# First version of a raw-Bass pairwise bilinear product kernel: two weight-resident phases, hi/lo float32r matmuls, hand-placed semaphores on five engines

A Trainium2 kernel in raw Bass, reviewed for correctness before it was run.

## The reference

~~~python
import numpy as np
import jax
import jax.numpy as jnp
def _softmax(x, axis=-1):
    return jax.nn.softmax(x, axis=axis)
def _gelu(x):
    return jax.nn.gelu(x, approximate=True)
def _silu(x):
    return jax.nn.silu(x)
def _sigmoid(x):
    return jax.nn.sigmoid(x)
def _layernorm(x, axis=-1, eps=1e-05):
    m = jnp.mean(x, axis=axis, keepdims=True)
    v = jnp.var(x, axis=axis, keepdims=True)
    return (x - m) / jnp.sqrt(v + eps)
def _scatter_add(tgt, idx, src, axis=0):
    return tgt.at[idx].add(src)
def _segment_sum(src, seg, n):
    return jax.ops.segment_sum(src, seg, n)
kernel_name = 'mk_rec_standalone_d1_rec_r8_9c8af6'
def setup_inputs(seed: int=0):
    np.random.seed(seed)
    _w = jnp.asarray
    def _rec_inputs():
        import jax
        import jax.numpy as jnp
        _rk = jax.random.key(seed)
        r_x = -0.000153849 + 1.00027 * jax.random.normal(jax.random.fold_in(_rk, 1), (2048, 24, 128), jnp.float32)
        return r_x
    r_x = _rec_inputs()
    def _L0_rec_setup():
        import jax, jax.numpy as jnp
        import numpy as np
        import itertools
        key = jax.random.key(seed)
        k1, k2 = jax.random.split(key)
        B, F, E = (256, 24, 128)
        P = F * (F - 1) // 2
        x = jax.random.normal(k1, (B, F, E), dtype=jnp.float32)
        W = jax.random.normal(k2, (P, E, E), dtype=jnp.float32) * (1.0 / np.sqrt(E))
        return {'x': x, 'W': W}
    _L0_rec_all = _L0_rec_setup()
    _L0_rec_in = {k: v for k, v in _L0_rec_all.items() if k in ('W',)}
    del _L0_rec_all
    return {'r_x': r_x, 'L0_rec_W': _L0_rec_in['W']}
def reference(r_x, L0_rec_W):
    import jax
    import jax.numpy as jnp
    def _L0_rec_ref(x, W):
        import jax, jax.numpy as jnp
        import numpy as np
        import itertools
        F = x.shape[1]
        pairs = np.array(list(itertools.combinations(range(F), 2)), dtype=np.int32)
        pi, pj = (pairs[:, 0], pairs[:, 1])
        xi = x[:, pi, :]
        xj = x[:, pj, :]
        p = jnp.einsum('bpe,pef->bpf', xi, W) * xj
        return p
    y = _L0_rec_ref(r_x, L0_rec_W)
    return y
_drawn_inputs = setup_inputs
def setup_inputs(seed=0):
    import zlib
    import numpy as np
    out = dict(_drawn_inputs(seed))
    spreads = {}
    factors = {}
    for name, (base, spread) in spreads.items():
        noise = np.random.default_rng([zlib.crc32(name.encode()), seed]).standard_normal(out[name].shape)
        drawn = base * np.exp(spread * noise) if base else spread * noise
        out[name] = jnp.asarray(drawn.astype(out[name].dtype))
    for name, factor in factors.items():
        out[name] = (out[name] * factor).astype(out[name].dtype)
    return out
~~~

## The kernel

A first version; none has passed the check yet.

The kernel computes every pair product `(x_i @ W_ij) * x_j` for 24 fields. It keeps half of the pair weights in SBUF at a time and runs all 16 batch tiles against each half. GpSimd splits x into a float32r high part and remainder, TensorE transposes both, and three float32r matmul terms per run (hi·hi, hi·lo, lo·hi) recover near-fp32 accuracy. VectorE multiplies each PSUM piece by `x_j`, and SP streams finished pieces out through six slots. The second half of the weights is loaded and split during the last tile of the first phase.

~~~python
import concourse.bass as bass
from concourse import mybir
from contextlib import ExitStack
P = 128
BANK_PAIRS = 4
PIECE_BANKS = 3
PIECE = BANK_PAIRS * PIECE_BANKS
UNIT_ROWS = 2
OUT_SLOTS = 6
class Phase:
    def __init__(self, first, last, fields, first_tile, tiles, units_before, chunks_before):
        self.rows = list(range(first, last))
        self.first_pair = sum(fields - 1 - i for i in range(first))
        pairs = [(i, j) for i in self.rows for j in range(i + 1, fields)]
        self.pairs = len(pairs)
        self.pieces = -(-self.pairs // PIECE)
        self.units = -(-len(self.rows) // UNIT_ROWS)
        self.first_tile, self.tiles = first_tile, tiles
        self.units_before, self.chunks_before = units_before, chunks_before
        assert self.pieces % OUT_SLOTS == 0 and self.units % 2 == 0
        self.runs = []
        for p in range(self.pieces):
            part, runs = pairs[p * PIECE:(p + 1) * PIECE], []
            for at, (i, j) in enumerate(part):
                if runs and runs[-1][0] == i:
                    runs[-1][2] += 1
                else:
                    runs.append([i, j, 1, at])
            self.runs.append(runs)
    def unit_rows(self, u):
        return self.rows[u * UNIT_ROWS:(u + 1) * UNIT_ROWS]
    def unit_of(self, i):
        return (i - self.rows[0]) // UNIT_ROWS
    def piece_pairs(self, p):
        return min(PIECE, self.pairs - p * PIECE)
    def units_starting(self, p):
        return [self.unit_of(i) for i, j, _, _ in self.runs[p]
                if j == i + 1 and i == self.unit_rows(self.unit_of(i))[0]]
    def slot_uses(self, t, u):
        return self.units_before // 2 + (t - self.first_tile) * (self.units // 2) + u // 2
def pair_products_kernel(nc, x, w, out):
    f32, f32r = mybir.dt.float32, mybir.dt.float32r
    ALU = mybir.AluOpType
    B, F, E = x.shape
    TILES = B // P
    CUT = 7
    ph0 = Phase(0, CUT, F, 0, TILES, 0, 0)
    ph1 = Phase(CUT, F - 1, F, TILES, TILES, TILES * ph0.units, ph0.pieces)
    assert ph0.pieces == ph1.pieces and TILES % 2 == 0 and E == P
    PIECES = ph0.pieces
    W_PAIRS = max(ph0.pairs, ph1.pairs)
    GROUP_USES = PIECES // 2
    SLOT_USES = PIECES // OUT_SLOTS
    x_v = x.rearrange("(t p) f e -> t p (f e)", p=P)
    w_v = w.rearrange("q e f -> e q f")
    out_v = out.rearrange("(t p) q f -> t p (q f)", p=P)
    with ExitStack() as ctx:
        def sb(name, shape, dt):
            return ctx.enter_context(nc.sbuf_tensor(name, shape, dt))
        def ps(name, shape):
            return ctx.enter_context(nc.psum_tensor(name, shape, f32))
        def sem(name):
            return ctx.enter_context(nc.semaphore(name))
        w_hi = sb("w_hi", [P, W_PAIRS * E], f32r)
        w_lo = sb("w_lo", [P, W_PAIRS * E], f32r)
        w_raw = [sb(f"w_raw{i}", [P, PIECE * E], f32) for i in range(2)]
        x_sb = [sb(f"x_sb{i}", [P, F * E], f32) for i in range(2)]
        x_split = [sb(f"x_split{i}", [P, UNIT_ROWS, 2, E], f32) for i in range(2)]
        xT = [sb(f"xT{i}", [P, UNIT_ROWS, 2, P], f32r) for i in range(2)]
        out_sb = [sb(f"out_sb{i}", [P, PIECE * E], f32) for i in range(OUT_SLOTS)]
        ident = sb("ident", [P, P], f32)
        ones = sb("ones", [P, UNIT_ROWS, E], f32)
        prod_ps = [ps(f"prod_ps{i}", [P, PIECE * E]) for i in range(2)]
        xT_ps = [ps(f"xT_ps{i}", [P, UNIT_ROWS, 2, P]) for i in range(2)]
        ident_zero = sem("ident_zero")
        ident_ready = sem("ident_ready")
        ones_ready = sem("ones_ready")
        x_loaded = [sem(f"x_loaded{i}") for i in range(2)]
        w_loaded = [sem(f"w_loaded{i}") for i in range(2)]
        w_hi_ready = sem("w_hi_ready")
        w_ready = sem("w_ready")
        x_hi_ready = sem("x_hi_ready")
        x_split_ready = [sem(f"x_split_ready{i}") for i in range(2)]
        transposed = [sem(f"transposed{i}") for i in range(2)]
        xT_ready = [sem(f"xT_ready{i}") for i in range(2)]
        prod_ready = sem("prod_ready")
        piece_done = [sem(f"piece_done{i}") for i in range(2)]
        out_sent = [sem(f"out_sent{i}") for i in range(OUT_SLOTS)]
        block = ctx.enter_context(nc.Block())
        @block.sync
        def _(sp):
            def load_x(ph, t, buf):
                cols = slice(ph.rows[0] * E, F * E)
                sp.dma_start(x_sb[buf][:, cols], x_v[t - ph.first_tile, :, cols]).then_inc(x_loaded[buf], 16)
            def load_w(ph, c):
                q, n = c * PIECE, ph.piece_pairs(c)
                k = ph.chunks_before + c
                if k >= 2:
                    sp.wait_ge(w_ready, k - 1)
                sp.dma_start(w_raw[k % 2][:, 0:n * E].rearrange("e (q f) -> e q f", f=E),
                             w_v[:, ph.first_pair + q:ph.first_pair + q + n, :]).then_inc(w_loaded[k % 2], 16)
            def send_piece(ph, t, p):
                n = ph.piece_pairs(p) * E
                c0 = (ph.first_pair + p * PIECE) * E
                sp.wait_ge(piece_done[p % 2], t * GROUP_USES + p // 2 + 1)
                sp.dma_start(out_v[t - ph.first_tile, :, c0:c0 + n],
                             out_sb[p % OUT_SLOTS][:, 0:n]).then_inc(out_sent[p % OUT_SLOTS], 16)
            def send_tile(ph, t):
                for p in range(PIECES):
                    send_piece(ph, t, p)
            def send_tile_and_load_w(ph, t, w_ph):
                for p in range(PIECES):
                    if p + 2 < w_ph.pieces:
                        load_w(w_ph, p + 2)
                    send_piece(ph, t, p)
            load_w(ph0, 0)
            load_x(ph0, 0, 0)
            load_w(ph0, 1)
            load_x(ph0, 1, 1)
            send_tile_and_load_w(ph0, 0, ph0)
            with sp.Fori(0, TILES // 2 - 1) as i:
                load_x(ph0, 2 * i + 2, 0)
                send_tile(ph0, 2 * i + 1)
                load_x(ph0, 2 * i + 3, 1)
                send_tile(ph0, 2 * i + 2)
            load_x(ph1, TILES, 0)
            load_w(ph1, 0)
            load_w(ph1, 1)
            send_tile_and_load_w(ph0, TILES - 1, ph1)
            with sp.Fori(TILES // 2, TILES - 1) as i:
                load_x(ph1, 2 * i + 1, 1)
                send_tile(ph1, 2 * i)
                load_x(ph1, 2 * i + 2, 0)
                send_tile(ph1, 2 * i + 1)
            load_x(ph1, 2 * TILES - 1, 1)
            send_tile(ph1, 2 * TILES - 2)
            send_tile(ph1, 2 * TILES - 1)
            for s in range(OUT_SLOTS):
                sp.wait_ge(out_sent[s], 2 * TILES * SLOT_USES * 16)
        @block.gpsimd
        def _(pool):
            nc.gpsimd.memset(ident[:], 0.0).then_inc(ident_zero, 1)
            nc.gpsimd.memset(ones[:], 1.0).then_inc(ones_ready, 1)
            pool.wait_ge(ident_zero, 1)
            nc.gpsimd.affine_select(out=ident[:], in_=ident[:], compare_op=ALU.not_equal, fill=1.0, base=0,
                                    pattern=[[-1, P]], channel_multiplier=1).then_inc(ident_ready, 1)
            pool.wait_ge(ones_ready, 1)
            def split_x(ph, t, buf, loads):
                pool.wait_ge(x_loaded[buf], loads * 16)
                for u in range(ph.units):
                    s, rows = u % 2, ph.unit_rows(u)
                    n = len(rows)
                    raw = x_sb[buf][:, rows[0] * E:(rows[0] + n) * E].rearrange("p (r e) -> p r e", e=E)
                    hi, lo = (x_split[s][:, 0:n, h, :].bitcast(f32r) for h in range(2))
                    pool.wait_ge(transposed[s], ph.slot_uses(t, u))
                    nc.gpsimd.tensor_tensor(hi, raw, ones[:, 0:n, :], ALU.mult).then_inc(x_hi_ready, 1)
                    pool.wait_ge(x_hi_ready, ph.units_before + (t - ph.first_tile) * ph.units + u + 1)
                    nc.gpsimd.tensor_tensor(lo, raw, x_split[s][:, 0:n, 0, :], ALU.subtract).then_inc(x_split_ready[s], 1)
            for ph in (ph0, ph1):
                with pool.Fori(ph.first_tile // 2, (ph.first_tile + TILES) // 2) as i:
                    split_x(ph, 2 * i, 0, i + 1)
                    split_x(ph, 2 * i + 1, 1, i + 1)
        @block.tensor
        def _(pe):
            def transpose_unit(ph, t, u):
                s = u % 2
                pe.wait_ge(x_split_ready[s], ph.slot_uses(t, u) + 1)
                for r in range(len(ph.unit_rows(u))):
                    for h in range(2):
                        last = nc.tensor.transpose(xT_ps[s][:, r, h, :], x_split[s][:, r, h, :], ident[:])
                last.then_inc(transposed[s], 1)
            def piece_products(ph, t, p, next_unit):
                prods = prod_ps[p % 2]
                pe.wait_ge(w_ready, ph.chunks_before + p + 1)
                pe.wait_ge(piece_done[p % 2], t * GROUP_USES + p // 2)
                starting = ph.units_starting(p)
                for i, j, n, at in ph.runs[p]:
                    u = ph.unit_of(i)
                    s, r = u % 2, (i - ph.rows[0]) % UNIT_ROWS
                    if u in starting and j == i + 1 and r == 0:
                        next_unit(u)
                        pe.wait_ge(xT_ready[s], ph.slot_uses(t, u) + 1)
                    cuts = [at] + [k for k in range(0, PIECE, BANK_PAIRS) if at < k < at + n] + [at + n]
                    parts = list(zip(cuts, cuts[1:]))
                    for h, w_parts in ((0, (w_hi, w_lo)), (1, (w_hi,))):
                        for a, b in parts:
                            for wt in w_parts:
                                last = nc.tensor.matmul(
                                    prods[:, a * E:b * E], xT[s][:, r, h, :],
                                    wt[:, (p * PIECE + a) * E:(p * PIECE + b) * E],
                                    start=(h == 0 and wt is w_hi), stop=(h == 1),
                                    skip_group_check=True)
                last.then_inc(prod_ready, 1)
            def tile_products(ph, t, following):
                def next_unit(u):
                    if u + 1 < ph.units:
                        transpose_unit(ph, t, u + 1)
                    elif following:
                        transpose_unit(following, t + 1, 0)
                for p in range(PIECES):
                    piece_products(ph, t, p, next_unit)
            pe.wait_ge(ident_ready, 1)
            transpose_unit(ph0, 0, 0)
            with pe.Fori(0, TILES - 1) as t:
                tile_products(ph0, t, ph0)
            tile_products(ph0, TILES - 1, ph1)
            with pe.Fori(TILES, 2 * TILES - 1) as t:
                tile_products(ph1, t, ph1)
            tile_products(ph1, 2 * TILES - 1, None)
        @block.scalar
        def _(act):
            def copy_transposed(ph, t, u):
                s, n = u % 2, len(ph.unit_rows(u))
                act.wait_ge(transposed[s], ph.slot_uses(t, u) + 1)
                nc.scalar.copy(xT[s][:, 0:n, :, :], xT_ps[s][:, 0:n, :, :]).then_inc(xT_ready[s], 1)
            def round_w(ph, c):
                k, n = ph.chunks_before + c, ph.piece_pairs(c) * E
                act.wait_ge(w_loaded[k % 2], (k // 2 + 1) * 16)
                nc.scalar.copy(w_hi[:, c * PIECE * E:c * PIECE * E + n], w_raw[k % 2][:, 0:n]).then_inc(w_hi_ready, 1)
            round_w(ph0, 0)
            copy_transposed(ph0, 0, 0)
            for p in range(PIECES):
                if p + 1 < PIECES:
                    round_w(ph0, p + 1)
                for u in ph0.units_starting(p):
                    if u + 1 < ph0.units:
                        copy_transposed(ph0, 0, u + 1)
            with act.Fori(1, TILES - 1) as t:
                for u in range(ph0.units):
                    copy_transposed(ph0, t, u)
            copy_transposed(ph0, TILES - 1, 0)
            for p in range(PIECES):
                for u in ph0.units_starting(p):
                    if u + 1 < ph0.units:
                        copy_transposed(ph0, TILES - 1, u + 1)
                act.wait_ge(prod_ready, (TILES - 1) * PIECES + p + 1)
                round_w(ph1, p)
            with act.Fori(TILES, 2 * TILES) as t:
                for u in range(ph1.units):
                    copy_transposed(ph1, t, u)
        @block.vector
        def _(dve):
            def split_w(ph, c):
                k, n = ph.chunks_before + c, ph.piece_pairs(c) * E
                cols = slice(c * PIECE * E, c * PIECE * E + n)
                dve.wait_ge(w_hi_ready, k + 1)
                nc.vector.tensor_tensor(w_lo[:, cols], w_raw[k % 2][:, 0:n], w_hi[:, cols].bitcast(f32),
                                        ALU.subtract).then_inc(w_ready, 1)
            def scale_piece(ph, t, buf, p):
                slot = p % OUT_SLOTS
                dve.wait_ge(prod_ready, t * PIECES + p + 1)
                dve.wait_ge(out_sent[slot], (t * SLOT_USES + p // OUT_SLOTS) * 16)
                for i, j, n, at in ph.runs[p]:
                    last = nc.vector.tensor_tensor(out_sb[slot][:, at * E:(at + n) * E],
                                                   prod_ps[p % 2][:, at * E:(at + n) * E],
                                                   x_sb[buf][:, j * E:(j + n) * E], ALU.mult)
                last.then_inc(piece_done[p % 2], 1)
            def scale_tile(ph, t, buf, loads):
                dve.wait_ge(x_loaded[buf], loads * 16)
                for p in range(PIECES):
                    scale_piece(ph, t, buf, p)
            split_w(ph0, 0)
            dve.wait_ge(x_loaded[0], 16)
            for p in range(PIECES):
                if p + 1 < PIECES:
                    split_w(ph0, p + 1)
                scale_piece(ph0, 0, 0, p)
            with dve.Fori(0, TILES // 2 - 1) as i:
                scale_tile(ph0, 2 * i + 1, 1, i + 1)
                scale_tile(ph0, 2 * i + 2, 0, i + 2)
            dve.wait_ge(x_loaded[1], TILES // 2 * 16)
            for p in range(PIECES):
                scale_piece(ph0, TILES - 1, 1, p)
                split_w(ph1, p)
            with dve.Fori(TILES // 2, TILES) as i:
                scale_tile(ph1, 2 * i, 0, i + 1)
                scale_tile(ph1, 2 * i + 1, 1, i + 1)
def kernel(r_x, L0_rec_W):
    import numpy as np
    import concourse.bacc as bacc
    from concourse.bass_utils import run_bass_kernel_spmd
    nc = bacc.Bacc("TRN2", target_bir_lowering=False, num_devices=1, dynamic_dma_scratch_size=1024)
    x, w = np.ascontiguousarray(r_x), np.ascontiguousarray(L0_rec_W)
    f32 = mybir.dt.float32
    x_d = nc.dram_tensor("x_dram", x.shape, f32, kind="ExternalInput").ap()
    w_d = nc.dram_tensor("w_dram", w.shape, f32, kind="ExternalInput").ap()
    out_d = nc.dram_tensor("out_dram", (x.shape[0], w.shape[0], w.shape[2]), f32, kind="ExternalOutput").ap()
    pair_products_kernel(nc, x_d, w_d, out_d)
    r = run_bass_kernel_spmd(nc, [{"x_dram": x, "w_dram": w}], core_ids=[0])
    return r.results[0]["out_dram"]
~~~

## The check

The check is the build for the chip, then a run in the instruction-level simulator with its race detector on. The run must end, and the outputs must be finite and agree with the reference within bounds. The ways it can end:

A. it passes
B. a data race: two accesses to the same memory (SBUF, PSUM or DRAM) that nothing orders, a PSUM bank conflict among them
C. a semaphore race: a wait that different increments can meet, or an increment or clear that is not ordered with a wait and can change what the wait sees
D. deadlock or hang: instructions wait on each other for ever, whether the build finds the cycle, the simulator stops, or the run times out
E. NaN or inf turns up in an output or on the way
F. wrong values: finite, but they differ from the reference by more than the check allows
G. a read of memory that was never written or still holds another tile's data, or an access out of bounds
H. the build refuses the kernel: no space, an operand or instruction that the hardware rules do not allow, or a check of the builder such as low-precision accumulation
I. the chip stops the program with an error

## The review, before the run

**Geometry.** `CUT = 7` gives 140 and 136 pairs, so both phases have 12 pieces, the last of 8 and 4 pairs. Units are 4 (the last with one row) and 8, both even. `GROUP_USES` is 6 and `SLOT_USES` is 2. `first_pair` of phase 1 is 140, and the pair order matches `itertools.combinations`.

**Space.** SBUF bytes per partition:
- `w_hi` and `w_lo`: 143360
- `w_raw`: 12288
- `x_sb`: 24576
- `x_split` and `xT`: 8192
- `out_sb`: 36864
- `ident` and `ones`: 1536

The sum is 226816. With 1024 of DMA scratch it is 227840, against 229376 on the Trainium skill's SBUF page. It fits with about 1,400 bytes spare, provided the scratch argument shrinks the usual 16 KiB reserve. PSUM uses 3+3+1+1 banks, exactly eight, all bank-aligned.

**prod_ps.** PE waits `piece_done[p % 2]` for `t * GROUP_USES + p // 2`, so piece p-2 has been read. DVE waits `prod_ready` for `t * PIECES + p + 1`. The two engines stay in different banks.

**Accumulation flags.** A start clears the written bits of the whole bank (the Trainium skill's PSUM page). Parts are cut at multiples of four pairs, so the parts of one run lie in different banks. Each run finishes all three terms before the next run starts in a shared bank. No open sum loses its bits, and no matmul exceeds 512 columns.

**xT_ps and xT.** Unit u+1 is transposed at the start of unit u. PE waited for `xT_ready` of unit u-1 earlier, so ACT has left that bank. The transposes follow the last matmul of unit u-1 in PE order, so `transposed` also protects `xT[s]` from ACT. `slot_uses` is 32 at the start of phase 1, equal to 16 tiles × 2.

**x_split.** Pool waits `transposed[s]` before rewriting. It waits on `x_hi_ready` between hi and lo, which the eight cores need. The phase 1 base of 64 matches 16 × 4.

**x_sb.** The load of tile t+2 follows `send_tile(t)`, whose last waits imply DVE finished. Through PE, they also imply Pool finished reading tile t. Load counts are t//2+1 in every waiter. Phase 1 reads only fields from 7 up, which are loaded.

**Weights.** `load_w` waits `w_ready` for k-1, so chunk k-2 has left `w_raw`. In the last phase 0 tile, ACT waits for `prod_ready` of piece p before overwriting `w_hi` chunk p. DVE overwrites `w_lo` only after scaling that piece. PE waits for 12+p+1 in phase 1.

**Output slots.** DVE waits `(t * SLOT_USES + p // OUT_SLOTS) * 16`, so each semaphore has one DMA in flight. The final wait of 1024 equals 64 sends × 16.

**Deadlock.**
- Tile 0: `load_w(p+2)` needs only split p, and DVE does split p+1 before scaling piece p.
- Phase change: ACT copies unit u+1 before waiting for piece p's products. PE needs it only when that unit starts. Chunk 14+p waits on split p, whose own chunk was issued two iterations earlier.
- PE's early transpose of tile t+1 needs a load issued before `send_tile(t)`.

No cycle appears.

**Loops.** Tile coverage is 0, 1–14, 15, 16–31 on ACT. SP, PE, DVE and Pool also cover 0–31 once each.

**Numerics and reads.** hi is written through a float32r view, so it is rounded, and the remainder is taken from the rounded value. Only lo·lo is dropped. Matmul operands are all written as float32r. Every column read was written: the one-row unit copies only `0:n`, and short pieces send only n pairs.

**Least trust.** The builder's limits deserve the least trust: the SBUF margin of about 1,400 bytes, the float32r views written by GpSimd, and register expressions in waits inside `Fori`.

A 73%, B 4%, C 2%, D 4%, E 1%, F 4%, G 2%, H 9%, I 1%

Forecast: A

## The result

The version passed the check.

## Why

The version passed. No earlier try and no run with a part left out is shown, so the reasons come from the code, and every slip below is not run.

**Product banks.** Each `prod_ps` buffer is three banks, used by alternate pieces. PE waits `pe.wait_ge(piece_done[p % 2], t * GROUP_USES + p // 2)`, which counts exactly the earlier pieces of that parity. DVE waits `t * PIECES + p + 1` on `prod_ready`. A count one lower on PE would let a start matmul run in banks that DVE is still reading.

**Accumulation in shared banks.** In piece 1 (pairs 12 to 23), row 0 takes places 0 to 10 and row 1 takes place 11. The third bank, places 8 to 11, therefore holds two groups. A start clears the written bits of the whole bank. It does no harm, because row 0 has had all three of its terms before row 1 starts. With the term loop outside the run loop, row 1's start would fall between row 0's terms, and row 0's next term would overwrite its sum: finite, wrong values. The cuts at multiples of `BANK_PAIRS` keep each matmul in one bank and at most 512 columns.

**Transposed x.** PE transposes unit u+1 at the start of unit u. It has by then waited for `xT_ready` of unit u-1, so ACT has left that `xT_ps` bank. The transposes come after unit u-1's matmuls in PE order, so `transposed` also tells ACT that `xT[s]` is free. This needs slots to alternate across tile borders, which the even unit counts give (4 and 8, asserted). An odd count would put a tile's last unit and the next tile's first unit in one slot.

**The hi and lo split on GpSimd.** The remainder reads what the previous Pool instruction wrote. `pool.wait_ge(x_hi_ready, ...)` stands between them with a count that rises by one per unit: 4 per tile for 16 tiles, then on from 64.

**Weight change during tile 15.** ACT overwrites chunk p of `w_hi` only after `act.wait_ge(prod_ready, (TILES - 1) * PIECES + p + 1)`, the last product that reads the old chunk. DVE overwrites `w_lo` after scaling the same piece. PE's phase 1 wait starts at 13 on `w_ready`, so it cannot take old weights for new ones. Without ACT's wait, `round_w` could write weights still in use.

**DMA semaphores.** Every output slot, x buffer and raw weight buffer has its own semaphore, with one transfer in flight. The output wait rises to 63 × 16 and ends at 64 × 16 = 1024.

**Space.** Tensors take 226816 bytes per partition of 229376. If `dynamic_dma_scratch_size=1024` counts bytes per partition, it leaves about 1,400 bytes. With a 16 KiB reserve only about 212,800 would remain, and the tensors would not fit.

**What is not settled.** The pass shows that the build took the allocation and the float32r views and that the values were within bounds. It does not show the error margin, nor whether all three product terms were needed.

## On a chip

The shrunken DMA scratch should not matter on a chip, since every DMA is issued from `sp`, and the Trainium skill's page "DMA: Bandwidth & Descriptors" says that path keeps no descriptor ring in SBUF. Nothing shown settles how silicon rounds float32r when GpSimd, ScalarE and VectorE write it, so the numeric margin there is open, as is the speed.

## The review in hindsight

The forecast was right. What decided it was closing each reuse with a count rather than by the look of the code. The line "The transposes follow the last matmul of unit u-1 in PE order, so `transposed` also protects `xT[s]` from ACT" matters most, because no separate semaphore guards the reuse of that buffer. The weight change was traced the same way, with ACT's and DVE's waits checked against the last reader of each chunk.

The distrust went to the builder's limits. The byte sum of 226816 was correct, and the build accepted it together with the float32r views and the register expressions in waits.

One reason was wrong without harm: the review says the eight cores need the `x_hi_ready` wait, but hi and lo cover the same partitions, so each core reads back what it wrote itself, and the cores are not what calls for that wait. Two gaps are also harmless. The numerics paragraph gives no error size, so its confidence rested on the form of the split alone. The setup of `ident` and `ones` was not walked: `pool.wait_ge(ident_zero, 1)` precedes `affine_select`, `pool.wait_ge(ones_ready, 1)` precedes the first split, and PE waits for `ident_ready`.

## What to carry to other kernels

When a buffer has no semaphore of its own, find the increment that implies its last reader is done, and check that the implication survives tile and phase borders; here even unit counts carry it. When several accumulation groups share a PSUM bank, check that each group receives all its terms before the next group's start, since a start clears the bits of the whole bank on the partition quadrants it writes. When resident weights are replaced in place, tie each overwrite to the last product that reads that chunk, and let the consumer's count continue across the change.
